# A change to a kernel

A Trainium2 kernel in raw Bass. Each change is traced through the code before it is run; then its result is given, and at the end why.

## The inputs

From the reference program:

~~~python
kernel_name = 'mk_adaln_d2_jaxref_r8_8c9f8e'
~~~

The reference program's inputs, by name, type and shape:

~~~text
L0_attn_x: float32 [8, 512, 128]
L0_attn_Wc_down: float32 [128, 64]
L0_attn_Wq_up: float32 [64, 128]
L0_attn_Wkv_up: float32 [64, 16]
L0_attn_Wc_proj: float32 [128, 128]
L0_ffn_Wr: float32 [128, 8]
L0_ffn_W1: float32 [8, 128, 512]
L0_ffn_b1: float32 [8, 512]
L0_ffn_W2: float32 [8, 512, 128]
L0_ffn_b2: float32 [8, 128]
L0_c: float32 [8, 128]
L0_wmod: float32 [128, 768]
L1_attn_W_qkv: float32 [128, 384]
L1_attn_ln_gamma: float32 [8]
L1_attn_ln_beta: float32 [8]
L1_attn_W_proj: float32 [128, 128]
L1_attn_b_proj: float32 [128]
L1_ffn_W_r: float32 [128, 128]
L1_ffn_W_k: float32 [128, 128]
L1_ffn_W_v: float32 [128, 128]
L1_ffn_mu_r: float32 [128]
L1_ffn_mu_k: float32 [128]
L1_c: float32 [8, 128]
L1_wmod: float32 [128, 768]
~~~

## The kernel

This version passes the check below. Parts that the changes do not touch are left out, as marked.

~~~python
from contextlib import ExitStack
import concourse.bass as bass
from concourse import mybir
F32 = mybir.dt.float32
BF16 = mybir.dt.bfloat16
I32 = mybir.dt.int32
ALU = mybir.AluOpType
ACT = mybir.ActivationFunctionType
AX_X = mybir.AxisListType.X
P = 128
NB, T, D = 8, 512, 128
NT = T // P
NTILE = NB * NT
NH, DH = 16, 8
# ... lines 15 to 20 left out
EPS = 1e-5
# ... lines 22 to 33 left out
def max_groups():
    out = []
    for g in range(NT):
        per = 512 // (P * (g + 1))
        out += [(g, list(range(h, h + per))) for h in range(0, NH, per)]
    return out
GROUPS = max_groups()
NGRP = len(GROUPS)
# ... lines 42 to 66 left out
MISC0 = {1: [("bc", -1)], 2: [("hT", 2)], 3: [("lat", 2)], 4: [("q", 2)], 5: [("k", 2), ("h2", -2)],
         6: [("v", 2), ("lg", -2)], 7: [("pj", -1)], 8: [("m", 1)]}
# ... lines 69 to 76 left out
def program(nc, ctx, ins, out, stop_after=None):
    def sb(name, shape, dt=F32):
        return ctx.enter_context(nc.sbuf_tensor(name, shape, dt))
# ... lines 80 to 89 left out
    d_q = [dram(f"d_q{i}", [PARTS, DH, NH, T], BF16) for i in range(2)]
# ... lines 91 to 93 left out
    d_r = [dram(f"d_r{i}", [NH, T], F32) for i in range(2)]
# ... lines 95 to 99 left out
    X = sb("X", [P, NTILE, D])
# ... lines 101 to 130 left out
    Q = [sb0(f"Q{i}", [P, NH, T], BF16) for i in range(QB)]
# ... lines 132 to 136 left out
    mv = [sb0(f"mv{i}", [P, NT, 2]) for i in range(2)]
    ve = sb0("ve", [P, NT])
    rs = [sb0(f"rs{i}", [P, NT]) for i in range(2)]
    xn = sb0("xn", [P, NT, D])
    hT = sb0("hT", [P, T])
# ... lines 142 to 150 left out
    lc = sb0("lc", [P, NH * T // P])
    rc = sb0("rc", [P, NH * T // P])
# ... lines 153 to 177 left out
    S = {n: sem("a0_" + n) for n in names}
# ... lines 179 to 189 left out
    def per_head(name):
        return bass.AP(ins[name].tensor, 0, [[0, NH], [1, DH], [1, 1]])
# ... lines 192 to 215 left out
    def _(pe):
# ... lines 217 to 232 left out
        def scores_T(b, s, half):
            g, i = STEPS[s]
            if s == 0 and half == 0:
                pe.wait_ge(DS[f"m_in{b % 2}"], 48 * (b // 2 + 1))
            t2 = 2 * (NSTEP * b + s) + half
            if t2 >= 2:
                pe.wait_ge(S["exp_done"], t2 - 1)
            for hh in range(2):
                hg = 2 * half + hh
                last = nc.tensor.matmul(ps_s[half][:, 512 * hh:512 * hh + 512], K[b % QB][0:KM, P * i:P * i + P],
                                        Q[b % QB][0:KM, 4 * hg:4 * hg + 4, P * g:P * g + P],
                                        start=True, stop=(i < g))
            if i == g:
                for hh in range(2):
                    last = nc.tensor.matmul(ps_s[half][:, 512 * hh:512 * hh + 512], maskT[:, :],
# ... lines 248 to 263 left out
        def maxima(b, groups):
            for k in groups:
                g, hs = GROUPS[k]
                G = NGRP * b + k
# ... lines 268 to 270 left out
                if G >= 2:
                    pe.wait_ge(S["red_done"], G - 1)
                for x, h in enumerate(hs):
                    nc.tensor.matmul(ps_mx[G % 2][:, x * w:(x + 1) * w], Q[b % QB][0:KR, h, P * g:P * g + P],
                                     K[b % QB][0:KR, 0:w], start=(x == 0), stop=False, skip_group_check=True)
                diag = ps_mx[G % 2][:, 0:len(hs) * w].rearrange("p (x w) -> p x w", w=w)[:, :, w - P:w]
                nc.tensor.matmul(diag, identb[:, :], bc(maskT[:, :].unsqueeze(1), [P, len(hs), P]),
                                 start=False, stop=True, skip_group_check=True).then_inc(S["mx_full"], 1)
        def misc(kind, b):
            acquire((kind, b))
            m = ps_misc
            if kind == "hT":
                pe.wait_ge(S["xn_rdy"], b + 1)
                for i in range(NT):
                    last = nc.tensor.transpose(m[:, P * i:P * i + P], xn[:, i, :], ident[:, :])
            elif kind == "lat":
                last = nc.tensor.matmul(m[0:LAT, :], w_down[:, :], hT[:, :], start=True, stop=True)
# ... lines 288 to 300 left out
            elif kind == "pj":
# ... lines 302 to 329 left out
    def _(act):
        act.wait_ge(s_w, 16 * N_W)
        nc.scalar.activation(sT_e[:, :, :], cT[:, :, :], ACT.Exp, scale=-1.0).then_inc(s_mod_e, 1)
# ... lines 333 to 335 left out
        def misc(kind, b):
            m = ps_misc
            if kind == "hT":
                full((kind, b))
                nc.scalar.activation(hT[:, :], m[:, :], ACT.Identity, bias=modT[:, 0, 0, b:b + 1],
                                     scale=modT[:, 0, 1, b:b + 1]).then_inc(S["misc_free"], 1)
# ... lines 342 to 369 left out
        for n in range(-LEAD, NB + TAIL):
            for s in range(NSTEP):
                t = NSTEP * n + s
                if 0 <= n < NB:
                    for half in range(2):
                        act.wait_ge(S["sT_full"], 2 * t + half + 1)
                        if t >= 2:
                            act.wait_ge(S["pv_done"], t - 1)
                        nc.scalar.activation(PR[t % 2][:, 2 * half:2 * half + 2, :],
                                             ps_s[half][:, :].rearrange("p (a f) -> p a f", a=2), ACT.Exp,
                                             scale=DH ** -0.5).then_inc(S["exp_done"], 1)
# ... lines 381 to 388 left out
                if s == 8 and 0 <= n - 2 < NB:
                    b = n - 2
                    act.wait_ge(S["misc_free"], M0.full(("lg", b)))
                    nc.scalar.activation(lgx[:, :, :], lge[:, :, :], ACT.Exp).then_inc(S["lgx_rdy"], 1)
        barrier(act, 2)
    @block.vector
    def _(dve):
        def lk(ins):
            link(dve, s_dve, ins)
# ... lines 398 to 411 left out
        nc.vector.tensor_tensor(siluT[:, :, :], siluT[:, :, :], cT[:, :, :], ALU.mult).then_inc(s_silu, 1)
# ... lines 413 to 421 left out
        for l in range(2):
            lk(nc.vector.tensor_scalar(gtmp[:, l, :, :], gates[:, l, :, :], 0.0, 2.0, ALU.is_ge, ALU.mult))
            lk(nc.vector.scalar_tensor_tensor(gates[:, l, :, :], gtmp[:, l, :, :], -1.0, gates[:, l, :, :],
                                              ALU.add, ALU.mult))
            lk(nc.vector.tensor_scalar(gates[:, l, :, :], gates[:, l, :, :], 0.25, None, ALU.max))
            lk(nc.vector.scalar_tensor_tensor(gates[:, l, :, :], gtmp[:, l, :, :], -1.0, gates[:, l, :, :],
                                              ALU.add, ALU.mult))
# ... lines 429 to 441 left out
        def norm_apply(dst, src, m_, r_, rdy):
            for i in range(NT):
                last = nc.vector.tensor_scalar(dst[:, i, :], src[:, i, :], m_[:, i, 0:1], r_[:, i:i + 1],
                                               ALU.subtract, ALU.mult)
            last.then_inc(rdy, 1)
        def misc(kind, b):
# ... lines 448 to 475 left out
            elif kind == "bc":
                dve.wait_ge(S["cb_rdy"], b + 1)
                nc.vector.tensor_tensor(wg[:, :], m[:, 0:D], w_cp[:, :], ALU.mult).then_inc(S["misc_free"], 1)
            elif kind == "pj":
                full((kind, b))
                nc.vector.tensor_tensor(X[:, NT * b:NT * b + NT, :], X[:, NT * b:NT * b + NT, :],
                                        m[:, :].rearrange("p (i d) -> p i d", i=NT), ALU.add).then_inc(S["misc_free"], 1)
# ... lines 483 to 490 left out
        for n in range(-LEAD, NB + TAIL):
            for s in range(NSTEP):
                b = n + 1
                if 0 <= b < NB:
                    for k in CHUNKS[s]:
                        g, hs = GROUPS[k]
                        G = NGRP * b + k
                        w = P * (g + 1)
                        dve.wait_ge(S["mx_full"], G + 1)
                        if k == 0 and b >= 2:
                            dve.wait_ge(S["misc_full"], M0.full(("m", b - 2)))
                        c = NH * g + hs[0]
                        nc.vector.tensor_reduce(MX[b % 2][:, c:c + len(hs)],
                                                ps_mx[G % 2][:, 0:len(hs) * w].rearrange("p (x w) -> p x w", w=w),
                                                AX_X, ALU.max).then_inc(S["red_done"], 1)
                b = n + 2
                if 0 <= b < NB and s == 0:
                    dve.wait_ge(s_x[b], 16)
                    norm_stats(X[:, NT * b:NT * b + NT, :], stat, mv[b % 2], S["mv_rdy"])
                if 0 <= b < NB and s == 1:
                    dve.wait_ge(S["rs_rdy"], b + 1)
                    if b >= 1:
                        dve.wait_ge(S["misc_full"], M0.full(("hT", b - 1)))
                    norm_apply(xn, X[:, NT * b:NT * b + NT, :], mv[b % 2], rs[b % 2], S["xn_rdy"])
                b = n - 2
                if 0 <= b < NB and s == 0:
                    dve.wait_ge(S["misc_free"], M0.full(("pj", b)))
# ... lines 518 to 533 left out
                if 0 <= b < NB and s == 9:
                    dve.wait_ge(S["lgx_rdy"], b + 1)
                    lk(nc.vector.tensor_reduce(lgs[:, :], lgx[:, :, :], AX_X, ALU.add))
# ... lines 537 to 539 left out
                    lk(nc.vector.tensor_tensor(tab[:, :, D:ROW], lgx[:, :, :], bc(lgr[:, :].unsqueeze(2), [P, NT, NE]),
                                               ALU.mult))
# ... lines 542 to 545 left out
    def _(pool):
        def lk(ins):
            link(pool, s_pool, ins)
        lk(nc.gpsimd.memset(ident[:, :], 0.0))
        lk(nc.gpsimd.affine_select(out=ident[:, :], in_=ident[:, :], compare_op=ALU.not_equal, fill=1.0, base=0,
                                   pattern=[[-1, P]], channel_multiplier=1))
        lk(nc.gpsimd.memset(identb[:, :], 0.0))
        lk(nc.gpsimd.affine_select(out=identb[:, :], in_=identb[:, :], compare_op=ALU.not_equal, fill=1.0, base=0,
                                   pattern=[[-1, P]], channel_multiplier=1))
        lk(nc.gpsimd.memset(maskT[:, :], 0.0))
        lk(nc.gpsimd.affine_select(out=maskT[:, :], in_=maskT[:, :], compare_op=ALU.is_ge, fill=-BIG, base=0,
                                   pattern=[[-1, P]], channel_multiplier=1))
        lk(nc.gpsimd.memset(onehot[:, :, :], 0.0))
        lk(nc.gpsimd.affine_select(out=onehot[:, :, :], in_=onehot[:, :, :], compare_op=ALU.not_equal, fill=1.0,
                                   base=0, pattern=[[-1, NB], [0, P]], channel_multiplier=1))
# ... lines 561 to 563 left out
        for n in range(-LEAD, NB + TAIL):
            for s in range(NSTEP):
                b = n + 2
                if 0 <= b < NB and s == 0:
                    pool.wait_ge(S["mv_rdy"], b + 1)
                    lk(nc.gpsimd.tensor_scalar(ve[:, :], mv[b % 2][:, :, 1], EPS, None, ALU.add))
                    nc.gpsimd.tensor_tensor(rs[b % 2][:, :], ve[:, :], neghalf[:, :], ALU.pow).then_inc(S["rs_rdy"], 1)
# ... lines 571 to 577 left out
                if 0 <= b < NB and s == 0:
                    pool.wait_ge(S["mv2_rdy"], b + 1)
                    lk(nc.gpsimd.tensor_scalar(ve2[:, :], mv2[:, :, 1], EPS, None, ALU.add))
                    nc.gpsimd.tensor_tensor(rs2[:, :], ve2[:, :], neghalf[:, :], ALU.pow).then_inc(S["rs2_rdy"], 1)
                if 0 <= b < NB and s == 3:
# ... lines 583 to 588 left out
                    lk(nc.gpsimd.tensor_tensor(h, xn2[:, :, :], bc(cbsb[b % 2][:, 1:2, :], [P, NT, D]), ALU.mult))
                    nc.gpsimd.tensor_tensor(h, h, bc(cbsb[b % 2][:, 0:1, :], [P, NT, D]),
                                            ALU.add).then_inc(S["h2_rdy"], 1)
                b = n - 1
                if 0 <= b < NB and s == 6:
                    pool.wait_ge(DS["yt_in"], 64 * (b + 1))
                    pool.wait_ge(DS["rl_in"], 16 * (b + 1))
                    if b >= 1:
                        pool.wait_ge(S["misc_full"], M0.full(("pj", b - 1)))
                    nc.gpsimd.tensor_tensor(yn[:, :], yt[:, :], rl[:, :], ALU.mult).then_inc(S["yn_rdy"], 1)
        barrier(pool, 2)
    @block.sync
    def _(sp):
# ... lines 602 to 621 left out
        for n in range(-LEAD, NB + TAIL):
            for s in range(NSTEP):
# ... lines 624 to 643 left out
                if 0 <= b < NB and s == 4:
# ... lines 645 to 650 left out
                    sp.dma_start(rl[:, :], bass.AP(r.tensor, 0, [[T, NH], [0, DH], [1, T]])).then_inc(DS["rl_in"], 16)
                b = n + 2
                if 0 <= b < NB and s == 5:
# ... lines 654 to 657 left out
                    for a in range(PARTS):
                        sp.dma_start(bass.AP(d_q[par].tensor, a * D * T, [[T, NH], [NH * T, DH], [1, T]]),
                                     qs[:, a, :]).then_inc(DS[f"q_st{par}"], 16)
                    sp.wait_ge(DS[f"q_st{par}"], 48 * (b // 2 + 1))
                    sp.dma_start(Q[b % QB][0:NPR].rearrange("r h q -> r (h q)"),
                                 bass.AP(d_q[par].tensor, 0, [[0, PARTS], [NH * T, PARTS * DH], [1, NH * T]])
# ... lines 664 to 675 left out
                if 0 <= b < NB and s == 8:
# ... lines 677 to 682 left out
                    for a in range(PARTS):
                        sp.dma_start(Q[b % QB][KR + a:KR + a + 1, :, :],
                                     bass.AP(d_m[par].tensor, a * 64 * P, [[P, NH], [NH * P, NT], [1, P]])
# ... lines 686 to 702 left out
    g.X = X
# ... lines 704 to 732 left out
def moe(nc, ctx, g):
    ph = ExitStack()
    def sb(name, shape, dt=F32):
        return ph.enter_context(nc.sbuf_tensor(name, shape, dt))
# ... lines 737 to 748 left out
    biti = sb("biti", [P, DIGITS, 3], I32)
    bitf = sb("bitf", [P, DIGITS])
    thr = sb("thr", [P, 1], I32)
    cand = sb("cand", [P, 3], I32)
    took = sb("took", [P, 3])
    takef = sb("takef", [P, 1])
    take = sb("take", [P, 1], I32)
# ... lines 756 to 767 left out
    posi = sb("posi", [P, NE, NTILE], I32)
    slot = sb("slot", [P, NE, NTILE], I32)
    stile = sb("stile", [P, NE, NTILE], I32)
# ... lines 771 to 776 left out
    idx = sb("idx", [P, NE, NS], I32)
# ... lines 778 to 808 left out
    def _(pool):
        def lk(ins):
            link(pool, s_pool, ins)
        lk(nc.gpsimd.memset(upper[:, :], 1.0))
        lk(nc.gpsimd.affine_select(out=upper[:, :], in_=upper[:, :], compare_op=ALU.is_ge, fill=0.0, base=-1,
                                   pattern=[[1, P]], channel_multiplier=-1))
        lk(nc.gpsimd.memset(group[:, :], 1.0))
        gv = group[:, :].rearrange("p (a b) -> p a b", b=NG)
        lk(nc.gpsimd.affine_select(out=gv, in_=gv, compare_op=ALU.is_ge, fill=0.0, base=0,
                                   pattern=[[-NG, NE], [0, NG]], channel_multiplier=1))
        lk(nc.gpsimd.affine_select(out=gv, in_=gv, compare_op=ALU.is_ge, fill=0.0, base=NG - 1,
                                   pattern=[[NG, NE], [0, NG]], channel_multiplier=-1))
# ... lines 821 to 830 left out
        def scatters(e):
            if e >= 1:
                pool.wait_ge(scat, 16 * NS * e)
            for k in range(NS):
                if k % 4 == 0:
                    pool.wait_ge(y_rdy, 2 * e + k // 4 + 1)
                nc.gpsimd.indirect_dma_start(out=g.d_acc, out_offset=bass.IndirectOffsetOnAxis(ap=idx[:, e, k:k + 1], axis=0),
                                             in_=Y[e % 2][:, k, :], in_offset=None,
                                             compute_op=ALU.add).then_inc(scat, 16)
# ... lines 840 to 848 left out
    def _(dve):
        def lk(ins):
            link(dve, s_dve, ins)
        V = nc.vector
        V.memset(ones[:, :], 1.0)
        V.memset(onesv[:, :, :], 1.0)
        for r in range(DIGITS):
# ... lines 856 to 858 left out
            V.memset(bitf[:, r:r + 1], float(place))
# ... lines 860 to 872 left out
        with dve.Fori(0, DIGITS // UNROLL) as q:
            for x in range(UNROLL):
# ... lines 875 to 878 left out
                for k in range(3):
                    last = V.tensor_scalar(hit[k][:, :], ST[:, :], cand[:, k:k + 1].bitcast(F32), None, ALU.is_ge,
                                           ALU.add, accum_out=cnt[:, k:k + 1])
                last.then_inc(cnt_rdy, 1)
                dve.wait_ge(sum_rdy, r + 1)
                V.tensor_scalar(took[:, :], ps_r[:, 0:3], float(CAP), None, ALU.is_ge, ALU.add,
                                accum_out=takef[:, 0:1]).then_inc(rnd, 1)
                dve.wait_ge(rnd, 4 * r + 2)
                V.tensor_tensor(take[:, :], takef[:, :], bitf[:, bass.ds(r, 1)], ALU.mult).then_inc(rnd, 1)
# ... lines 888 to 897 left out
        lk(V.tensor_reduce(need[:, :], ps_r[:, 256:512].rearrange("p (e t) -> p e t", t=NTILE), AX_X, ALU.add))
        lk(V.tensor_scalar(need[:, :], need[:, :], -1.0, float(CAP), ALU.mult, ALU.add))
        def ranks(dst, ps):
            lk(V.tensor_copy(tot[:, :, :], ps[:, 256:512].rearrange("p (e t) -> p e t", t=NTILE)))
            lk(V.tensor_tensor_scan(run[:, :, :].rearrange("p e t -> p (e t)"),
                                    onesv[:, :, :].rearrange("p e t -> p (e t)"),
                                    tot[:, :, :].rearrange("p e t -> p (e t)"), 0.0, ALU.mult, ALU.add))
            lk(V.tensor_tensor(run[:, :, :], run[:, :, :], tot[:, :, :], ALU.subtract))
            lk(V.tensor_tensor(dst[:, :, :], run[:, :, :], ps[:, 0:256].rearrange("p (e t) -> p e t", t=NTILE), ALU.add))
# ... lines 907 to 910 left out
        lk(V.tensor_tensor(sel[:, :, :], sel[:, :, :], eq[:, :, :], ALU.mult))
        V.tensor_tensor(sel[:, :, :], sel[:, :, :], gt[:, :, :], ALU.add).then_inc(sel_rdy, 1)
# ... lines 913 to 919 left out
        lk(V.tensor_tensor(slotf[:, :, :], slotf[:, :, :], sel[:, :, :], ALU.mult))
        lk(V.tensor_scalar_add(slotf[:, :, :], slotf[:, :, :], -1.0))
        lk(V.tensor_copy(stilef[:, :, :], stile[:, :, :]))
        for k in range(NS):
            lk(V.scalar_tensor_tensor(A[:, :, :, k], stilef[:, :, :], float(P * k),
                                   bc(iota[:, 0:NTILE].unsqueeze(1), full3), ALU.is_equal, ALU.mult))
            lk(V.tensor_scalar(A[:, :, :, NS + k], stilef[:, :, :], float(P * k), iota_p[:, 0:1], ALU.is_equal, ALU.mult))
# ... lines 927 to 931 left out
        def index(e):
            dve.wait_ge(l_ps, e + 1)
            lk(V.tensor_copy(lst[:, :], ps_l[:, 0:2 * NS]))
            nc.vector.scalar_tensor_tensor(lstf[:, :], lst[:, 0:NS], float(P), lst[:, NS:2 * NS], ALU.mult,
                                           ALU.add).then_inc(l_free, 1)
# ... lines 937 to 942 left out
        for e in range(NE):
# ... lines 944 to 946 left out
            for h in range(2):
# ... lines 948 to 950 left out
                V.tensor_tensor(yb[:, :].rearrange("p (k d) -> p k d", d=D),
                                ps_o[h][:, :].rearrange("p (k d) -> p k d", d=D),
                                bc(B2[:, e:e + 1, :], [P, 4, D]), ALU.add).then_inc(o_cp, 1)
# ... lines 954 to 958 left out
                V.tensor_tensor(Y[e % 2][:, 4 * h:4 * h + 4, :], yb[:, :].rearrange("p (k d) -> p k d", d=D),
                                bc(XG[e % 3][:, 4 * h:4 * h + 4, D + e:D + e + 1], [P, 4, D]),
                                ALU.mult).then_inc(y_rdy, 1)
# ... lines 962 to 978 left out
                T_.matmul(ps_r[:, 0:3], group[:, :], cnt[:, :], start=True, stop=True).then_inc(sum_rdy, 1)
        pe.wait_ge(th_in, 1)
        T_.transpose(ps_r[:, P:2 * P], thb[:, :], g.ident[:, :]).then_inc(th_ps, 1)
        flat = lambda t: t[:, :, :].rearrange("p e t -> p (e t)")
        pe.wait_ge(gt_rdy, 1)
        T_.matmul(ps_r[:, 256:512], ones[:, :], flat(gt), start=True, stop=True).then_inc(gt_ps, 1)
        for rdy, x, ps, done in ((eq_rdy, eq, ps_x[0], eq_ps), (sel_rdy, sel, ps_x[1], sel_ps)):
            pe.wait_ge(rdy, 1)
            T_.matmul(ps[:, 0:256], upper[:, :], flat(x), start=True, stop=True)
            T_.matmul(ps[:, 256:512], ones[:, :], flat(x), start=True, stop=True).then_inc(done, 1)
        def lists(e):
            pe.wait_ge(R_rdy, e + 1)
            if e >= 1:
                pe.wait_ge(l_free, e)
            for t in range(NTILE):
                last = T_.matmul(ps_l[:, 0:2 * NS], R[e % 2][:, t, :], A[:, e, t, :], start=(t == 0), stop=(t == NTILE - 1))
            last.then_inc(l_ps, 1)
        def rows_T(e):
            pe.wait_ge(gat[e % 3], 16 * NS * (e // 3 + 1))
            for h in range(2):
                if e >= 1:
                    pe.wait_ge(x_cp, 2 * e - 1 + h)
                for k in range(4):
                    last = T_.transpose(ps_x[h][:, P * k:P * k + P], XG[e % 3][:, 4 * h + k, 0:D], g.ident[:, :])
                last.then_inc(x_ps, 1)
        def first(e):
            for h in range(2):
                pe.wait_ge(x_cp, 2 * e + h + 1)
                for c in range(NC_DI):
                    u = NC_DI * (2 * e + h) + c
                    if u >= 2:
                        pe.wait_ge(h_cp, u - 1)
                    T_.matmul(ps_h[u % 2][:, :], g.w1[:, e, P * c:P * c + P], XT[e % 2][:, 512 * h:512 * h + 512],
                              start=True, stop=True).then_inc(h_ps, 1)
        def second(e):
            for h in range(2):
                pe.wait_ge(h_cp, NC_DI * (2 * e + h + 1))
                if e >= 1:
                    pe.wait_ge(o_cp, 2 * e - 1 + h)
                for k in range(4):
                    for c in range(NC_DI):
                        last = T_.matmul(ps_o[h][:, P * k:P * k + P], H[h][:, c, P * k:P * k + P], g.w2[:, e, c, :],
                                         start=(c == 0), stop=(c == NC_DI - 1))
                last.then_inc(o_ps, 1)
        lists(0)
        lists(1)
        rows_T(0)
        for e in range(NE):
            first(e)
            if e + 2 < NE:
                lists(e + 2)
            if e + 1 < NE:
                rows_T(e + 1)
            second(e)
        barrier(pe, 3)
    @block.scalar
    def _(act):
        nc.scalar.activation(SCh[:, 0, :, :], g.SC[:, :, 0:NG], ACT.Copy)
        nc.scalar.activation(SCh[:, 1, :, :], g.SC[:, :, NG:2 * NG], ACT.Copy).then_inc(sc_rdy, 1)
        for e in range(NE):
            for h in range(2):
                act.wait_ge(x_ps, 2 * e + h + 1)
                if e >= 2 and h == 0:
                    act.wait_ge(h_ps, 2 * NC_DI * (e - 1))
                nc.scalar.activation(XT[e % 2][:, 512 * h:512 * h + 512], ps_x[h][:, :], ACT.Copy).then_inc(x_cp, 1)
            for h in range(2):
                if e >= 1:
                    act.wait_ge(o_ps, 2 * e - 1 + h)
                for c in range(NC_DI):
                    u = NC_DI * (2 * e + h) + c
                    act.wait_ge(h_ps, u + 1)
                    nc.scalar.activation(H[h][:, c, :], ps_h[u % 2][:, :], ACT.Gelu,
                                         bias=g.b1T[:, e, c:c + 1]).then_inc(h_cp, 1)
        barrier(act, 3)
    @block.sync
# ... lines 1054 to 1065 stand in the diff
        with nc.Block() as block:
            @block.sync
            def _(sp):
                sp.dma_start(out.rearrange("b t d -> (b t) d"), g.d_acc).then_inc(sd, 16)
                sp.wait_ge(sd, 16)
        return
    ph = ExitStack()
    def sb(name, shape, dt=F32):
        return ph.enter_context(nc.sbuf_tensor(name, shape, dt))
    def sem(name):
        return ctx.enter_context(nc.semaphore(name))
    def bc(ap, shape):
        return ap.to_broadcast(shape)
    X, modT, ident = g.X, g.modT, g.ident
    wqk = g.w_qkv[:, 0:2 * D]
    WT = sb("WT", [P, 3, D])
    GG = sb("GG", [P, NB, 3, D])
# ... lines 1083 to 1089 stand in the diff
    QT = [sb(f"QT{i}", [P, T]) for i in range(2)]
    KT = sb("KT", [P, T])
    VB = [sb(f"VB{i}", [P, NT, 2, HU, 2 * DV]) for i in range(3)]
    AC = sb("AC", [P, NT, D])
    stat = sb("bstat", [P, NT, 6])
    mv = sb("bmv", [P, NT, 2])
    ve = sb("bve", [P, NT])
    rs = sb("brs", [P, NT])
    xn = sb("bxn", [P, NT, D])
    hT = sb("bhT", [P, T])
# ... lines 1100 to 1106 stand in the diff
    SU = [sb(f"SU{i}", [P, 512]) for i in range(2)]
    PB = [sb(f"PB{i}", [P, 512]) for i in range(2)]
    PT = [sb(f"PT{i}", [P, 512]) for i in range(2)]
    rcp = sb("rcp", [P, 2, NH])
    YN = sb("YN", [P, NT, D])
    yT = sb("yT", [P, T])
    stat2 = sb("bstat2", [P, NT, 6])
    mv2 = sb("bmv2", [P, NT, 2])
    ve2 = sb("bve2", [P, NT])
    rs2 = sb("brs2", [P, NT])
    xn2 = sb("bxn2", [P, NT, D])
    GT = sb("GT", [P, T + 1])
    t1 = sb("t1", [P, 2, T])
    xm = sb("xm", [P, 2, T])
    KA = sb("KA", [P, T])
    KA2 = sb("KA2", [P, T])
    RT = sb("RT", [P, T])
    OU = sb("OU", [P, NT, D])
# ... lines 1125 to 1131 stand in the diff
    k_in = [sem(f"b1_keys_in{i}") for i in range(2)]
    acc_in, o_st = sem("b1_acc_in"), sem("b1_out_stored")
    s_dve, s_pool = sem("b1_dve_chain"), sem("b1_pool_chain")
    order = [(kind, n + o) for n in range(-LEAD1, NB + TAIL1) for u in range(NU)
             for kind, o in MISC1.get(u, []) if 0 <= n + o < NB]
    M = Misc(order, 2)
    def link(eng, s, ins):
        g.chains[id(s)] = g.chains.get(id(s), 0) + 1
        ins.then_inc(s, 1)
        eng.wait_ge(s, g.chains[id(s)])
    def barrier(eng, k):
        eng.drain().then_inc(g.s_phase, 1)
        eng.wait_ge(g.s_phase, 5 * k)
    def m_of(u):
        return ps_m[M.bank(u)]
    def full(eng, u):
        eng.wait_ge(S[f"misc_full{M.bank(u)}"], M.full(u))
    def free(u):
        return S[f"misc_free{M.bank(u)}"]
    def evacuated(eng, u):
        eng.wait_ge(free(u), M.full(u))
    block = ph.enter_context(nc.Block())
    @block.tensor
    def _(pe):
        T_ = nc.tensor
        for k in range(3):
            last = T_.transpose(ps_m[0][:, P * k:P * k + P], g.w_cm[:, k, :], ident[:, :])
        last.then_inc(S["wT_ps"], 1)
        for b in range(NB):
            if b >= 2:
                pe.wait_ge(S["gg"], b - 1)
            for k, (l, c) in enumerate(((0, 5), (1, 2), (1, 5))):
                last = T_.matmul(ps_s[b % 2][:, D * k:D * k + D], g.onehot[:, b, :], g.modR[:, l, D * c:D * c + D],
                                 start=True, stop=True)
            last.then_inc(S["gg_ps"], 1)
        barrier(pe, 4)
        def misc(kind, b):
            u = (kind, b)
            m = m_of(u)
            if M.full(u) >= 2:
                pe.wait_ge(free(u), M.full(u) - 1)
            if kind == "hT":
                pe.wait_ge(S["xn"], b + 1)
                for i in range(NT):
                    last = T_.transpose(m[:, P * i:P * i + P], xn[:, i, :], ident[:, :])
            elif kind[:2] == "qk":
                i = int(kind[2])
                evacuated(pe, ("hT", b))
                T_.matmul(m[:, 0:2 * D], hT[:, P * i:P * i + P], wqk, start=True, stop=True)
                for w in range(2):
                    for h2 in range(2):
                        last = T_.matmul(m[64 * h2:64 * h2 + 64, 2 * D + 64 * w:2 * D + 64 * w + 64],
                                         hT[:, P * i + 64 * w:P * i + 64 * w + 64],
                                         g.w_qkv[:, 2 * D:3 * D].rearrange("c (a b d) -> c b a d", b=2, d=DH)[:, h2],
                                         start=True, stop=True, tile_position=(0, 64 * h2), skip_group_check=True)
            elif kind == "kT" or kind == "qT":
                pe.wait_ge(S["qkn"], b + 1)
                o = D if kind == "kT" else 0
                for i in range(NT):
                    last = T_.transpose(m[:, P * i:P * i + P], QKN[:, i, o:o + D], ident[:, :])
            elif kind == "yT":
                pe.wait_ge(S["yn"], NT * (b + 1))
                for i in range(NT):
                    last = T_.transpose(m[:, P * i:P * i + P], YN[:, i, :], ident[:, :])
            elif kind == "pj":
                evacuated(pe, ("yT", b))
                for i in range(NT):
                    last = T_.matmul(m[:, P * i:P * i + P], yT[:, P * i:P * i + P], WPG[:, b, :], start=True, stop=True)
            elif kind == "gT":
                pe.wait_ge(S["xn2"], b + 1)
                for i in range(NT):
                    last = T_.transpose(m[:, P * i:P * i + P], xn2[:, i, :], ident[:, :])
            elif kind == "ck":
                pe.wait_ge(S["xm"], b + 1)
                last = T_.matmul(m[:, :], WT[:, 1, :], xm[:, 1, :], start=True, stop=True)
            elif kind == "cr":
                for i in range(NT):
                    last = T_.matmul(m[:, P * i:P * i + P], xm[:, 0, P * i:P * i + P], WT[:, 0, :], start=True, stop=True)
            elif kind == "kv":
# ... lines 1211 to 1214 left out
        def scores(U):
            b, u = divmod(U, NU)
            i, hh = divmod(u, 2)
            if u == 0:
                evacuated(pe, ("qT", b))
                pe.wait_ge(k_in[b % 2], 16 * NH * (b // 2 + 1))
# ... lines 1221 to 1250 left out
        for n in range(-LEAD1, NB + TAIL1):
            for u in range(NU):
                U = NU * n + u
                if 0 <= U < NU * NB:
                    scores(U)
                for kind, o in MISC1.get(u, []):
                    if (kind, n + o) in M:
                        misc(kind, n + o)
                if 0 <= U - 1 < NU * NB:
                    transposes(U - 1)
                if 0 <= U - 2 < NU * NB:
                    values(U - 2)
    @block.scalar
    def _(act):
        A_ = nc.scalar
        for b in range(NB):
            act.wait_ge(S["gg_ps"], b + 1)
            A_.activation(GG[:, b, :, :], ps_s[b % 2][:, 0:3 * D].rearrange("p (k d) -> p k d", d=D),
                          ACT.Copy).then_inc(S["gg"], 1)
        barrier(act, 4)
        def misc(kind, b):
            u = (kind, b)
            m = m_of(u)
            if kind == "hT":
                full(act, u)
                A_.activation(hT[:, :], m[:, :], ACT.Identity, bias=modT[:, 1, 0, b:b + 1],
                              scale=modT[:, 1, 1, b:b + 1]).then_inc(free(u), 1)
            elif kind[:2] == "qk":
                i = int(kind[2])
                t = NT * b + i
                full(act, u)
                if t >= 2:
                    act.wait_ge(S["var"], t - 1)
                A_.activation(sq[t % 2][:, :], m[:, 0:2 * D], ACT.Square).then_inc(S["sq"], 1)
                if i == 0 and b >= 2:
                    act.wait_ge(S["qkn"], b - 1)
                A_.activation(QK[b % 2][:, i, :], m[:, 0:2 * D], ACT.Copy).then_inc(S["qk_cp"], 1)
            elif kind == "kT":
                full(act, u)
                if b >= 1:
                    act.wait_ge(k_in[(b - 1) % 2], 16 * NH * ((b - 1) // 2 + 1))
                A_.activation(KT[:, :], m[:, :], ACT.Identity, bias=g.beta[:, 0:1], scale=g.gamma[:, 0:1]
                              ).then_inc(free(u), 1)
            elif kind == "qT":
                full(act, u)
                if b >= 2:
                    act.wait_ge(S["s_ps"], NU * (b - 1))
                A_.activation(QT[b % 2][:, :], m[:, :], ACT.Identity, bias=g.beta[:, 0:1], scale=g.gamma[:, 0:1]
                              ).then_inc(free(u), 1)
            elif kind == "yT":
                full(act, u)
                A_.activation(yT[:, :], m[:, :], ACT.Copy).then_inc(free(u), 1)
            elif kind == "gT":
                full(act, u)
                if b >= 1:
                    act.wait_ge(S["xm"], b)
                A_.activation(GT[:, 1:T + 1], m[:, :], ACT.Identity, bias=modT[:, 1, 3, b:b + 1],
                              scale=modT[:, 1, 4, b:b + 1]).then_inc(free(u), 1)
            elif kind == "ck":
                full(act, u)
                if b >= 1:
                    act.wait_ge(S["ka2"], b)
                A_.activation(KA[:, :], m[:, :], ACT.Relu).then_inc(free(u), 1)
            elif kind == "cr":
                full(act, u)
                if b >= 1:
                    evacuated(act, ("kv", b - 1))
                A_.activation(RT[:, :], m[:, :], ACT.Tanh, scale=0.5).then_inc(free(u), 1)
        for n in range(-LEAD1, NB + TAIL1):
            for u in range(NU):
                U = NU * n + u
                if 0 <= U < NU * NB:
                    act.wait_ge(S["sub"], U + 1)
                    if U >= 2:
                        act.wait_ge(S["t_ps"], U - 1)
                    A_.activation(PB[U % 2][:, :], SU[U % 2][:, :], ACT.Exp).then_inc(S["exp"], 1)
# ... lines 1327 to 1340 stand in the diff
                        act.wait_ge(S["v_ps"], U - 2)
                    A_.activation(PT[(U - 1) % 2][:, :], ps_t[(U - 1) % 2][:, :], ACT.Copy).then_inc(S["pt"], 1)
    @block.vector
    def _(dve):
        V = nc.vector
        def lk(ins):
            link(dve, s_dve, ins)
        V.memset(KB[0][:, :, :], 0.0)
        for v in VB:
            lk(V.memset(v[:, :, :, :, :], 0.0))
# ... lines 1351 to 1357 stand in the diff
        V.tensor_scalar(m1[:, :], g.mu[:, :], -1.0, 1.0, ALU.mult, ALU.add)
        dve.wait_ge(S["wT_ps"], 1)
        V.tensor_copy(WT[:, :, :], ps_m[0][:, 0:3 * D].rearrange("p (k d) -> p k d", d=D)).then_inc(S["wT"], 1)
        dve.wait_ge(S["wT"], 1)
        dve.wait_ge(S["gg"], NB)
        V.scalar_tensor_tensor(WVG[:, :, :], bc(WT[:, 2:3, :], [P, NB, D]), 0.5, GG[:, :, 2, :], ALU.mult, ALU.mult)
        barrier(dve, 4)
        def norm_stats(src, st, m_, rdy):
            for i in range(NT):
                last = V.bn_stats(st[:, i, :], src[:, i, :])
            lk(last)
            for i in range(NT):
                last = V.bn_aggr(m_[:, i, :], st[:, i, :])
            last.then_inc(rdy, 1)
        def norm_apply(dst, src, m_, r_, rdy):
            for i in range(NT):
                last = V.tensor_scalar(dst[:, i, :], src[:, i, :], m_[:, i, 0:1], r_[:, i:i + 1],
                                       ALU.subtract, ALU.mult)
            last.then_inc(rdy, 1)
        def misc(kind, b):
            u = (kind, b)
            m = m_of(u)
            if kind[:2] == "qk":
                i = int(kind[2])
                t = NT * b + i
                full(dve, u)
                if b >= 3:
                    dve.wait_ge(S["v_ps"], NU * (b - 3) + 2 * i + 2)
                mv4 = m[:, 2 * D:3 * D].rearrange("p (w a d) -> p w a d", w=2, d=DH)
                dve.wait_ge(S["qk_cp"], t + 1)
                V.tensor_copy(VB[b % 3][0:64, i, :, :, 0:DH], mv4[0:64])
                V.tensor_copy(VB[b % 3][64:P, i, :, :, DV:DV + DH], mv4[64:P]).then_inc(free(u), 1)
                dve.wait_ge(S["sq"], t + 1)
                if i == 0 and b >= 1:
                    dve.wait_ge(S["rq"], b)
                V.tensor_reduce(var[:, i, :], sq[t % 2][:, :].rearrange("p (h d) -> p h d", d=DH), AX_X,
                                ALU.add).then_inc(S["var"], 1)
            elif kind == "pj":
                full(dve, u)
                dve.wait_ge(S["bp"], b + 1)
                Xb = X[:, NT * b:NT * b + NT, :]
                V.tensor_tensor(Xb, Xb, m[:, :].rearrange("p (i d) -> p i d", i=NT), ALU.add).then_inc(free(u), 1)
                evacuated(dve, u)
                norm_stats(Xb, stat2, mv2, S["mv2"])
            elif kind == "kv":
                full(dve, u)
                evacuated(dve, ("cr", b))
                if b >= 1:
                    dve.wait_ge(S["xo"], b)
                V.scalar_tensor_tensor(OU[:, :, :].rearrange("p i d -> p (i d)"), RT[:, :], 1.0, m[:, :], ALU.add,
                                       ALU.mult).then_inc(free(u), 1)
        for n in range(-LEAD1, NB + TAIL1):
            for u in range(NU):
                U = NU * n + u
                b = n + 1
                if 0 <= b < NB and u == 0:
                    dve.wait_ge(S["rq"], b + 1)
                    dve.wait_ge(S["qk_cp"], NT * (b + 1))
                    if b >= 1:
                        full(dve, ("kT", b - 1))
                        full(dve, ("qT", b - 1))
                    V.tensor_tensor(QKN[:, :, :].rearrange("p i (h d) -> p (i h) d", d=DH),
                                    QK[b % 2][:, :, :].rearrange("p i (h d) -> p (i h) d", d=DH),
                                    bc(rq[:, :, :].rearrange("p i h -> p (i h)").unsqueeze(2),
                                       [P, NT * 2 * NH, DH]), ALU.mult).then_inc(S["qkn"], 1)
                if 0 <= U < NU * NB:
                    dve.wait_ge(S["s_ps"], U + 1)
                    s3 = ps_s[U % 2][:, :].rearrange("p (h s) -> p h s", h=HU)
                    V.tensor_reduce(mxs[U % 2][:, :], s3, AX_X, ALU.max).then_inc(S["max"], 1)
                    dve.wait_ge(S["max"], U + 1)
                    if U >= 2:
                        dve.wait_ge(S["exp"], U - 1)
                    V.tensor_tensor(SU[U % 2][:, :].rearrange("p (h s) -> p h s", h=HU), s3,
                                    bc(mxs[U % 2][:, :].unsqueeze(2), [P, HU, 512 // HU]),
                                    ALU.subtract).then_inc(S["sub"], 1)
                for kind, o in MISC1.get(u, []):
                    if (kind, n + o) in M:
                        misc(kind, n + o)
                W = U - 3
                if 0 <= W < NU * NB and W % 2 == 1:
                    tile = W // 2
                    i = tile % NT
                    dve.wait_ge(S["v_ps"], W + 1)
                    v3 = ps_v[tile % 2][:, 0:NH * DV].rearrange("p (h x) -> p h x", x=DV)
                    lk(V.reciprocal(rcp[:, tile % 2, :], v3[:, :, DH]))
                    if i == 0 and tile >= NT:
# ... lines 1444 to 1456 stand in the diff
                        full(dve, ("cr", b - 1))
                    V.scalar_tensor_tensor(xm[:, 0, :], GT[:, 0:T], m1[:, 0:1], t1[:, 0, :], ALU.mult, ALU.add)
                    V.scalar_tensor_tensor(xm[:, 1, :], GT[:, 0:T], m1[:, 1:2], t1[:, 1, :], ALU.mult,
                                           ALU.add).then_inc(S["xm"], 1)
                b = n + 3
                if 0 <= b < NB and u == 2:
                    Xb = X[:, NT * b:NT * b + NT, :]
                    dve.wait_ge(S["accg"], b + 1)
                    V.tensor_tensor(Xb, Xb, AC[:, :, :], ALU.add).then_inc(S["xadd"], 1)
                    dve.wait_ge(S["xadd"], b + 1)
                    norm_stats(Xb, stat, mv, S["mv"])
                if 0 <= b < NB and u == 5:
                    dve.wait_ge(S["rs"], b + 1)
                    if b >= 1:
                        full(dve, ("hT", b - 1))
                    norm_apply(xn, X[:, NT * b:NT * b + NT, :], mv, rs, S["xn"])
    @block.gpsimd
    def _(pool):
        G = nc.gpsimd
        def lk(ins):
            link(pool, s_pool, ins)
        G.memset(KB[1][:, :, :], 0.0)
        pool.wait_ge(S["gg"], NB)
        G.tensor_tensor(WPG[:, :, :], GG[:, :, 1, :], bc(g.w_proj[:, :].unsqueeze(1), [P, NB, D]), ALU.mult)
        G.tensor_tensor(BPG[:, :, :], GG[:, :, 1, :], bc(g.b_proj[:, :].unsqueeze(1), [P, NB, D]), ALU.mult)
        barrier(pool, 4)
        def rstd(ve_, m_, dst, rdy):
            lk(G.tensor_scalar(ve_[:, :], m_[:, :, 1], EPS, None, ALU.add))
            G.tensor_tensor(dst[:, :], ve_[:, :], g.neghalf[:, :], ALU.pow).then_inc(rdy, 1)
        for n in range(-LEAD1, NB + TAIL1):
            for u in range(NU):
                b = n + 3
                if 0 <= b < NB and u == 0:
                    pool.wait_ge(acc_in, 16 * (b + 1))
                    G.tensor_tensor(AC[:, :, :], AC[:, :, :], bc(GG[:, b, 0:1, :], [P, NT, D]), ALU.mult
                                    ).then_inc(S["accg"], 1)
                if 0 <= b < NB and u == 3:
                    pool.wait_ge(S["mv"], b + 1)
                    rstd(ve, mv, rs, S["rs"])
                if 0 <= b < NB and u == 7:
                    Xb = X[:, NT * b:NT * b + NT, :]
# ... lines 1498 to 1530 stand in the diff
                    G.tensor_tensor(Xb, Xb, OU[:, :, :], ALU.add).then_inc(S["xo"], 1)
    @block.sync
    def _(sp):
        barrier(sp, 4)
        ov = out.rearrange("b (i p) d -> b p i d", p=P)
        for n in range(-LEAD1, NB + TAIL1):
            for u in range(NU):
                b = n + 3
                if 0 <= b < NB and u == 0:
                    if b >= 1:
                        sp.wait_ge(S["xadd"], b)
# ... lines 1542 to 1548 stand in the diff
                        sp.wait_ge(S["s_ps"], NU * (b - 1))
                    for h in range(NH):
# ... lines 1551 to 1557 stand in the diff
    ph.close()
_INS = ["L0_attn_x", "L0_attn_Wc_down", "L0_attn_Wq_up", "L0_attn_Wkv_up", "L0_attn_Wc_proj", "L0_ffn_Wr", "L0_ffn_W1",
        "L0_ffn_b1", "L0_ffn_W2", "L0_ffn_b2", "L0_c", "L0_wmod", "L1_attn_W_qkv", "L1_attn_ln_gamma",
        "L1_attn_ln_beta", "L1_attn_W_proj", "L1_attn_b_proj", "L1_ffn_W_r", "L1_ffn_W_k", "L1_ffn_W_v",
        "L1_ffn_mu_r", "L1_ffn_mu_k", "L1_c", "L1_wmod"]
def kernel(**inputs):
    import numpy as np
    import concourse.bacc as bacc
    from concourse.bass_utils import run_bass_kernel_spmd
    nc = bacc.Bacc("TRN2", target_bir_lowering=False, num_devices=1)
    arrays, aps = {}, {}
    for name in _INS:
        a = np.ascontiguousarray(inputs[name])
        arrays[name] = a
        aps[name] = nc.dram_tensor(name, a.shape, mybir.dt.from_np(a.dtype), kind="ExternalInput").ap()
    out = nc.dram_tensor("y", (NB, T, D), F32, kind="ExternalOutput").ap()
    build(nc, aps, out)
    r = run_bass_kernel_spmd(nc, [arrays], core_ids=[0])
    return r.results[0]["y"]
~~~

## The check

Each version is built for the chip and then run in the instruction-level simulator with its race detector on. The run must end, and the outputs must be finite and agree with the reference within bounds. A version can fail by a data race, a semaphore race, a deadlock, NaN or inf, wrong values, a read of memory that it has not written, or a refusal by the build. The simulator fills memory that was never written with NaN and refuses most reads of bytes that still belong to an earlier tile.

## Change 1, to the kernel above

~~~diff
--- before.py
+++ after.py
@@ -1054,12 +1054,13 @@
     def _(sp):
         barrier(sp, 3)
     ph.close()
-MISC1 = {0: [("qk0", 2), ("ck", -2)], 1: [("qk1", 2), ("cr", -2)], 2: [("kT", 1), ("qk2", 2), ("yT", -1)],
-         3: [("qT", 1), ("qk3", 2), ("pj", -1), ("kv", -2)], 6: [("gT", -1)], 7: [("hT", 3)]}
+MISC1 = {0: [("qk0", 2)], 1: [("kT", 1), ("qk1", 2)], 2: [("qT", 1), ("qk2", 2), ("ck", -2)],
+         3: [("yT", -1), ("cr", -2)], 4: [("pj", -1), ("qk3", 2)], 5: [("kv", -2)], 6: [("hT", 3)], 7: [("gT", -1)]}
 LEAD1, TAIL1 = 3, 3
 NU = 2 * NT
 HU = NH // 2
 DV = DH + 1
+RSQRT_MAGIC = float(0x5F3759DF)
 def block1(nc, ctx, g, out, dump=False):
     if dump:
         sd = ctx.enter_context(nc.semaphore("dumped"))
@@ -1083,7 +1084,6 @@
     WPG = sb("WPG", [P, NB, D])
     WVG = sb("WVG", [P, NB, D])
     BPG = sb("BPG", [P, NB, D])
-    eps = sb("eps", [P, 1])
     gmean = sb("gmean", [P, 2 * NH])
     m1 = sb("m1", [P, 2])
     KB = [sb(f"KB{i}", [P, NH, T]) for i in range(2)]
@@ -1100,7 +1100,8 @@
     sq = [sb(f"sq{i}", [P, 2 * D]) for i in range(2)]
     QK = [sb(f"QK{i}", [P, NT, 2 * D]) for i in range(2)]
     var = sb("var", [P, NT, 2 * NH])
-    lnv = sb("lnv", [P, NT, 2 * NH])
+    nwt = sb("nwt", [P, NT, 2 * NH])
+    half = sb("half", [P, NT, 2 * NH], I32)
     rq = sb("rq", [P, NT, 2 * NH])
     QKN = sb("QKN", [P, NT, 2 * D])
     mxs = [sb(f"mxs{i}", [P, HU]) for i in range(2)]
@@ -1125,7 +1126,7 @@
     ps = [ph.enter_context(nc.psum_tensor(f"b1ps{i}", [P, 512], F32)) for i in range(8)]
     ps_s, ps_t, ps_v, ps_m = ps[0:2], ps[2:4], ps[4:6], ps[6:8]
     names = ["wT_ps", "wT", "gg_ps", "gg", "s_ps", "max", "sub", "exp", "t_ps", "pt", "v_ps", "yn",
-             "accg", "xadd", "mv", "rs", "xn", "qk_cp", "sq", "var", "lnv", "rq0", "rq", "qkn", "bp",
+             "accg", "xadd", "mv", "rs", "xn", "qk_cp", "sq", "var", "rq0", "rq", "qkn", "bp",
              "mv2", "rs2", "xn2", "t1", "xm", "ka2", "xo", "misc_free0", "misc_free1",
              "misc_full0", "misc_full1"]
     S = {n: sem("b1_" + n) for n in names}
@@ -1327,14 +1328,6 @@
                 for kind, o in MISC1.get(u, []):
                     if (kind, n + o) in M:
                         misc(kind, n + o)
-                b = n + 2
-                if 0 <= b < NB and u == 4:
-                    act.wait_ge(S["var"], NT * (b + 1))
-                    A_.activation(lnv[:, :, :], var[:, :, :], ACT.Ln, bias=eps[:, 0:1], scale=1.0 / DH).then_inc(S["lnv"], 1)
-                    act.wait_ge(S["lnv"], b + 1)
-                    if b >= 1:
-                        act.wait_ge(S["qkn"], b)
-                    A_.activation(rq[:, :, :], lnv[:, :, :], ACT.Exp, scale=-0.5).then_inc(S["rq0"], 1)
                 if 0 <= U - 1 < NU * NB:
                     act.wait_ge(S["t_ps"], U)
                     if U - 1 >= 2:
@@ -1351,7 +1344,6 @@
             V.memset(v[0:64, :, :, :, DH:DV], 1.0)
             V.memset(v[64:P, :, :, :, DV + DH:2 * DV], 1.0)
         V.memset(GT[:, 0:1], 0.0)
-        V.memset(eps[:, :], EPS)
         qk4 = wqk.rearrange("c (h d) -> c h d", d=DH)
         lk(V.tensor_reduce(gmean[:, :], qk4, AX_X, ALU.add))
         lk(V.scalar_tensor_tensor(qk4, bc(gmean[:, :].unsqueeze(2), [P, 2 * NH, DH]), -1.0 / DH, qk4, ALU.mult, ALU.add))
@@ -1444,13 +1436,23 @@
                         full(dve, ("yT", tile // NT - 1))
                     V.tensor_tensor(YN[:, i, :].rearrange("p (h d) -> p h d", d=DH), v3[:, :, 0:DH],
                                     bc(rcp[:, tile % 2, :].unsqueeze(2), [P, NH, DH]), ALU.mult).then_inc(S["yn"], 1)
+                b = n + 2
+                if 0 <= b < NB and u == 4:
+                    dve.wait_ge(S["var"], NT * (b + 1))
+                    lk(V.tensor_scalar(var[:, :, :], var[:, :, :], 1.0 / DH, EPS, ALU.mult, ALU.add))
+                    lk(V.tensor_scalar(half[:, :, :], var[:, :, :].bitcast(I32), 1, None, ALU.logical_shift_right))
+                    if b >= 1:
+                        dve.wait_ge(S["qkn"], b)
+                    V.tensor_scalar(rq[:, :, :].bitcast(I32), half[:, :, :], -1.0, RSQRT_MAGIC, ALU.mult,
+                                    ALU.add).then_inc(S["rq0"], 1)
                 b = n - 1
-                if 0 <= b < NB and u == 5:
+                if 0 <= b < NB and u == 6:
                     dve.wait_ge(S["rs2"], b + 1)
                     if b >= 1:
                         full(dve, ("gT", b - 1))
                     norm_apply(xn2, X[:, NT * b:NT * b + NT, :], mv2, rs2, S["xn2"])
-                if 0 <= b < NB and u == 7:
+                b = n - 2
+                if 0 <= b < NB and u == 1:
                     dve.wait_ge(S["t1"], b + 1)
                     if b >= 1:
                         full(dve, ("ck", b - 1))
@@ -1498,33 +1500,36 @@
                     pool.wait_ge(S["xn"], b + 1)
                     G.tensor_tensor(Xb, Xb, bc(BPG[:, b:b + 1, :], [P, NT, D]), ALU.add).then_inc(S["bp"], 1)
                 b = n + 2
+                if 0 <= b < NB and u == 6:
+                    pool.wait_ge(S["rq0"], b + 1)
+                    v_, y_, w_ = var[:, :, :], rq[:, :, :], nwt[:, :, :]
+                    for step in range(3):
+                        lk(G.tensor_tensor(w_, v_, y_, ALU.mult))
+                        lk(G.tensor_tensor(w_, w_, y_, ALU.mult))
+                        lk(G.tensor_scalar(w_, w_, -0.5, 1.5, ALU.mult, ALU.add))
+                        last = G.tensor_tensor(y_, y_, w_, ALU.mult)
+                        if step < 2:
+                            lk(last)
+                    last.then_inc(S["rq"], 1)
+                b = n - 1
                 if 0 <= b < NB and u == 5:
-                    pool.wait_ge(S["rq0"], b + 1)
-                    v_, y_ = var[:, :, :], rq[:, :, :]
-                    lk(G.tensor_scalar(v_, v_, 1.0 / DH, EPS, ALU.mult, ALU.add))
-                    lk(G.tensor_tensor(v_, v_, y_, ALU.mult))
-                    lk(G.tensor_tensor(v_, v_, y_, ALU.mult))
-                    lk(G.tensor_scalar(v_, v_, -0.5, 1.5, ALU.mult, ALU.add))
-                    G.tensor_tensor(y_, y_, v_, ALU.mult).then_inc(S["rq"], 1)
-                b = n - 1
-                if 0 <= b < NB and u == 4:
                     pool.wait_ge(S["mv2"], b + 1)
                     rstd(ve2, mv2, rs2, S["rs2"])
-                if 0 <= b < NB and u == 6:
+                b = n - 2
+                if 0 <= b < NB and u == 0:
                     uu = ("gT", b)
                     evacuated(pool, uu)
                     if b >= 1:
                         pool.wait_ge(S["xm"], b)
                     G.tensor_scalar(t1[:, 0, :], GT[:, 1:T + 1], g.mu[:, 0:1], None, ALU.mult)
                     G.tensor_scalar(t1[:, 1, :], GT[:, 1:T + 1], g.mu[:, 1:2], None, ALU.mult).then_inc(S["t1"], 1)
-                b = n - 2
-                if 0 <= b < NB and u == 1:
+                if 0 <= b < NB and u == 3:
                     uu = ("ck", b)
                     evacuated(pool, uu)
                     if b >= 1:
                         full(pool, ("kv", b - 1))
                     G.tensor_tensor(KA2[:, :], KA[:, :], KA[:, :], ALU.mult).then_inc(S["ka2"], 1)
-                if 0 <= b < NB and u == 4:
+                if 0 <= b < NB and u == 6:
                     uu = ("kv", b)
                     evacuated(pool, uu)
                     Xb = X[:, NT * b:NT * b + NT, :]
@@ -1542,7 +1547,7 @@
                     sp.dma_start(AC[:, :, :], g.d_acc[T * b:T * b + T, :].rearrange("(i p) d -> p i d", p=P)
                                  ).then_inc(acc_in, 16)
                 b = n + 1
-                if 0 <= b < NB and u == 3:
+                if 0 <= b < NB and u == 2:
                     uu = ("kT", b)
                     evacuated(sp, uu)
                     if b >= 2:
@@ -1551,7 +1556,7 @@
                         sp.dma_start(KB[b % 2][DH * h:DH * h + DH, h, :], KT[DH * h:DH * h + DH, :]
                                      ).then_inc(k_in[b % 2], 16)
                 b = n - 2
-                if 0 <= b < NB and u == 5:
+                if 0 <= b < NB and u == 7:
                     sp.wait_ge(S["xo"], b + 1)
                     sp.dma_start(ov[b], X[:, NT * b:NT * b + NT, :]).then_inc(o_st, 16)
         sp.wait_ge(o_st, 16 * NB)
~~~

### Trace

1. The diff, in order.
   - `MISC1`: still 13 units per n, but the slots and the `ps_m` bank order move. `RSQRT_MAGIC` is new.
   - `eps` goes. `lnv` becomes `nwt` (F32) and `half` (I32). Semaphore `lnv` goes.
   - ACT loses its Ln/Exp block at u=4. The DVE memset of `eps` goes.
   - DVE gains the seed block at u=4 (`var`, `half`, `rq`). xn2 moves from u=5 to 6, and xm from (n-1, u=7) to (n-2, u=1).
   - Pool: Newton at u=6, rstd2 at 5, t1 at (n-2, 0), KA2 at 3, xo at 6.
   - SP: the key copy moves from u=3 to 2, and the output store from 5 to 7.

2. Is each seed operand legal, and is its value right? `half` takes `var.bitcast(I32)` shifted right by 1. The Trainium skill's page on DVE scalar operands and raw-bit mode says a logical shift is exact on the raw 32-bit lane. Then `half * -1.0 + RSQRT_MAGIC` runs in fp32, where integers above 2^24 round. The magic constant is about 1.6e9, with fp32 spacing 128, and `half` is near 0.5e9, with spacing 32. The error is some hundred units of the bit pattern, about 1e-5 relative. The int32 result is positive and in range. Three Newton steps take a 3.5% seed error to about 2e-3, then 5e-6, then fp32 rounding. `var/DH + EPS` is positive. The values hold.

3. Who writes `var`, `half`, `rq` and `nwt` before each read? At (n, u=4), DVE `misc` runs qk3 for n+2, whose reduce gives `var` its last slice; then `dve.wait_ge(S["var"], NT * (b + 1))` covers all four. Scaling and shift each pass `lk`. The seed increments `rq0`, and Pool waits `rq0 >= b+1`. Every Newton operation is linked except the last, which increments `rq`. Pool operations with no wait are not ordered between cores, but the next batch's first operation waits for a later `rq0`. DVE reaches that only after qk0's `dve.wait_ge(S["rq"], b)`. That wait also covers reuse of `var` and `nwt`, and `half` through `rq0` before it. The old readers of `rq` are covered by `qkn >= b`.

4. Does the removed ACT block take a needed wait with it? It held var, lnv and qkn waits. ACT still guards `sq` by `var >= t-1`, and `QK` by `qkn >= b-1` at i=0. `PB` and `PT` have their own. Nothing printed still uses `eps` or `S["lnv"]`.

5. PE order for a middle n is qk0, kT, qk1, qT, qk2, ck, yT, cr, pj, qk3, kv, hT, gT. With two banks each unit waits for the release of the one two before it; 13 being odd only swaps the banks each n.
   - kT needs gT(n-2) released: ACT at (n-1, 7).
   - qk1 needs qk0: DVE at u=0, before its u=1 work.
   - qT needs kT, and ck needs qT: ACT, no later than its u=2 work before ck.
   - yT needs qk2, cr needs ck, pj needs yT, qk3 needs cr, kv needs pj, hT needs qk3, gT needs kv. Each is released in an earlier slot, or earlier in order.
   
   No unit waits for its own successor. Releases by ACT and DVE into one bank's semaphore alternate through PE, so each count has one meaning.

6. Can the ck chain stop? PE at u=2 waits `xm >= n-1`. DVE gives it at u=1 after `t1`, which Pool gives at u=0 after gT(n-2) was evacuated by ACT at (n-1, 7). That gT waits for xm of n-3, done at (n-1, 1). DVE's ck and cr guards concern n-3, at (n-1, 2) and (n-1, 3). PE cr has no xm wait of its own, but follows ck, whose wait covers both halves.

7. KA2 and kv: ACT evacuates ck(n-2) at u=2, Pool squares at u=3 once kv(n-3) is full, and PE kv stands at u=5. PE kv's opening lines are left out, so its own wait is not judged; the unit is unchanged and still follows ck and cr. DVE kv waits for cr evacuated and for `xo` of n-3, from Pool (n-1, 6). ACT's `RT` write waits for kv(n-3) evacuated. Pool's u=3 rstd needs DVE's stats from u=2, which need `accg` from Pool u=0. No cycle.

8. yT and pj: the last YN tile of batch n-1 has W = 8(n-1)+7, so DVE makes it at (n, 2). Its `v_ps` comes from PE u=1. PE yT at u=3 waits for it. The next overwrite, W = 8n+1, is at u=4 and waits for yT(n-1) full. pj at u=4 follows ACT yT. ACT's next `yT` write follows PE's yT(b), issued after pj(b-1). The Trainium skill's TensorE page says matmuls start and end in program order, so that reader is finished.

9. The second norm: DVE pj at u=4 gives mv2, Pool rs2 at u=5, DVE xn2 at u=6, PE gT at u=7. Pool's rewrite of `rs2` waits for a newer mv2, issued behind the old norm_apply on DVE's FIFO. The xn2 guard waits for the previous gT.

10. hT moves to u=6: `xn` is applied at DVE u=5, with `rs` from Pool u=3. Does ACT overwrite `hT[:, :]` while qk3 reads it? qk3 is now at u=4, and ACT has waited for its full signal before ACT hT.

11. SP at u=2: kT(n+1) is evacuated at ACT u=1, and `s_ps >= NU*n` holds once PE completes batch n-1, whose scores it issues before (n, 0). ACT's next KT write waits for `k_in`. PE has consumed the old `k_in` count before batch b+2's copies start. The store at u=7 follows `xo` at Pool u=6; the next AC load needs only `xadd` of the previous n.

12. V slots: qk_i of n+2 needs `v_ps >= 8(n-1)+2i+2`. For i=3 that is `values` at PE (n, 1), and DVE asks at u=4. For i=2 it is (n-1, 7), asked at u=2. Both are met.

13. Ends: hT(0) runs at n=-3, qk(0) at -2, kT(0) at -1. Last, xm(7), KA2(7), kv(7) and the store fall at n=9, and the loop ends at 10. Space grows by about half a KiB per partition, and the whole total cannot be formed.

14. Weighing: no fault follows from the printed lines. The riskiest access is Pool's Newton update of `rq`, which reads `var`, beside DVE's next reduce into `var`; `dve.wait_ge(S["rq"], b)` closes it. What remains is the unseen head of PE kv and the builder's handling of the int32 tensor_scalar. A pass is the forecast.

Verdict before the run: it passes the check (chance of passing: 86 in 100).

### Result

The version passed the check.

## Why change 1 passed

A near version failed with a data race:

~~~text
RaceCondition: Single-core race (core 0)
READ(var) without proper synchronization with prior op WRITE(var) which is DVE instruction #1049, but this READ is only synchronized with DVE instructions through #1042.
Prior Instruction I-10682 : DVE TensorReduce wait:S[b1_sq]>=4 out=[dt.float32@var_set+96:[[128, 128], [1, 32]]] in=[dt.float32@sq1_set:[[256, 128], [8, 32], [1, 8]]] op=AluOpType.add axis=AxisListType.X  update:S[b1_var]++1
[cut]
~~~

From that version to this one:

~~~diff
--- before.py
+++ after.py
@@ -1439,4 +1439,5 @@
                 b = n + 2
                 if 0 <= b < NB and u == 4:
+                    dve.wait_ge(S["var"], NT * (b + 1))
                     lk(V.tensor_scalar(var[:, :, :], var[:, :, :], 1.0 / DH, EPS, ALU.mult, ALU.add))
                     lk(V.tensor_scalar(half[:, :, :], var[:, :, :].bitcast(I32), 1, None, ALU.logical_shift_right))
~~~

The easiest place to break is the new DVE seed block. At u=4, `misc` for qk3 issues the last `V.tensor_reduce(var[:, i, :], ...)`, and the first seed instruction then reads all of `var` on the same engine. The reduce carries only `.then_inc(S["var"], 1)` and is not passed through `lk`, so for the first two batches (n < 0) queue order alone stands between write and read; from n = 0 on, the linked `V.reciprocal` of the same slot also stands between them. `dve.wait_ge(S["var"], NT * (b + 1))` closes that gap: it asks for four reduces per batch.

The near version lacks only this line. Its message names the write as the DVE TensorReduce with `wait:S[b1_sq]>=4` and `var_set+96` as output, which is batch 0, i = 3. The read of `var` is synchronized only through #1042, before #1049. The cut text does not print the reading instruction; it is likely the `tensor_scalar` that scales `var`.

The rule comes from the message, and the Trainium skill's VectorE page agrees: a DRAIN does not make a same-engine read-after-write safe. In the kernel before the change, the reader was ACT, protected by `act.wait_ge(S["var"], NT * (b + 1))`. The block's move to DVE kept that wait. Later accesses hold through `lk`, `rq0`, `rq` and `qkn`. How the near version behaves on a chip: not run.

The trace in hindsight. The forecast was right. Step 3 decided it: it names qk3's reduce as the writer of the last slice of `var` and the wait on `S["var"]` as what covers all four, exactly the line whose absence fails the near version. Step 4 lists the same wait in the removed ACT block. Step 14 ranks Pool's Newton work beside the next reduce as riskiest; `dve.wait_ge(S["rq"], b)` does order that pair. The pass settles, for the simulator, the doubts about the int32 `tensor_scalar`, the seed's accuracy within the check's bounds, and space. Steps 7 and 14 left PE kv's opening lines unjudged, and step 13 could not form the space total.

To carry over. When a block moves onto the engine that produces its input, check that the wait on the producer's semaphore moves with it, because VectorE queue order does not make a read of the preceding instruction's output safe.
